# A change to a kernel

A Trainium2 kernel in raw Bass. Each change is traced through the code before it is run; then its result is given, and at the end why.

## The inputs

From the reference program:

~~~python
kernel_name = 'mk_adaln_d1_jaxref_r8_9ca452'
_drawn_inputs = setup_inputs
def setup_inputs(seed: int=0):
    np.random.seed(seed)
    _w = jnp.asarray
    def _L0_attn_setup():
        import jax, jax.numpy as jnp
        import numpy as np
        B, T, C, H = (2, 256, 128, 16)
        D_K = C // H
        key = jax.random.key(seed)
        kx, kq, kk, kv, ko = jax.random.split(key, 5)
        std_qkv = (2.0 / (C + H * D_K)) ** 0.5
        std_o = (2.0 / (H * D_K + C)) ** 0.5
        return {'x': jax.random.normal(kx, (B, T, C), dtype=jnp.float32), 'Q': jax.random.normal(kq, (C, H, D_K), dtype=jnp.float32) * std_qkv, 'K': jax.random.normal(kk, (C, H, D_K), dtype=jnp.float32) * std_qkv, 'V': jax.random.normal(kv, (C, H, D_K), dtype=jnp.float32) * std_qkv, 'O': jax.random.normal(ko, (H * D_K, C), dtype=jnp.float32) * std_o}
    _L0_attn_in = _L0_attn_setup()
    def _L0_ffn_setup():
        import jax, jax.numpy as jnp
        import numpy as np
        E = 8
        K = 2
        CAP_FACTOR = 1.0
        key = jax.random.key(seed)
        ks = jax.random.split(key, 5)
        B, T, C, H = (4, 256, 128, 512)
        x = jax.random.normal(ks[0], (B, T, C), dtype=jnp.float32)
        Wr = jax.random.normal(ks[1], (C, E), dtype=jnp.float32) * 0.02
        br = jnp.zeros((E,), jnp.float32)
        W1 = jax.random.normal(ks[2], (E, C, H), dtype=jnp.float32) * 0.02
        b1 = jnp.zeros((E, H), jnp.float32)
        W2 = jax.random.normal(ks[3], (E, H, C), dtype=jnp.float32) * 0.02
        b2 = jnp.zeros((E, C), jnp.float32)
        return {'x': x, 'Wr': Wr, 'br': br, 'W1': W1, 'b1': b1, 'W2': W2, 'b2': b2}
    _L0_ffn_in = _L0_ffn_setup()
    _L0_c = _w((lambda *s: np.random.randn(*s).astype(np.float32) * 0.05)(8, 128))
    _L0_wmod = _w((lambda *s: np.random.randn(*s).astype(np.float32) * 0.05)(128, 6 * 128) * 128 ** (-0.5))
    _d = {'L0_attn_x': _L0_attn_in['x'], 'L0_attn_Q': _L0_attn_in['Q'], 'L0_attn_K': _L0_attn_in['K'], 'L0_attn_V': _L0_attn_in['V'], 'L0_attn_O': _L0_attn_in['O'], 'L0_ffn_Wr': _L0_ffn_in['Wr'], 'L0_ffn_br': _L0_ffn_in['br'], 'L0_ffn_W1': _L0_ffn_in['W1'], 'L0_ffn_b1': _L0_ffn_in['b1'], 'L0_ffn_W2': _L0_ffn_in['W2'], 'L0_ffn_b2': _L0_ffn_in['b2'], 'L0_c': _L0_c, 'L0_wmod': _L0_wmod}
    _x0 = _d['L0_attn_x']
    _d['L0_attn_x'] = jax.random.normal(jax.random.fold_in(jax.random.key(seed), 1), (8, 512, 128), dtype=_x0.dtype)
    del _x0
    return _d
def setup_inputs(seed=0):
    import zlib
    import numpy as np
    out = dict(_drawn_inputs(seed))
    spreads = {'L0_ffn_br': (0.0, 0.498), 'L0_ffn_b1': (0.0, 0.8), 'L0_ffn_b2': (0.0, 0.588)}
    factors = {'L0_ffn_Wr': 4.224, 'L0_ffn_W1': 7.452, 'L0_ffn_W2': 6.787}
    for name, (base, spread) in spreads.items():
        noise = np.random.default_rng([zlib.crc32(name.encode()), seed]).standard_normal(out[name].shape)
        drawn = base * np.exp(spread * noise) if base else spread * noise
        out[name] = jnp.asarray(drawn.astype(out[name].dtype))
    for name, factor in factors.items():
        out[name] = (out[name] * factor).astype(out[name].dtype)
    return out
~~~

## The kernel

This version passes the check below. Parts that the changes do not touch are left out, as marked.

~~~python
from contextlib import ExitStack
import concourse.bass as bass
from concourse import mybir
F32 = mybir.dt.float32
BF16 = mybir.dt.bfloat16
U32 = mybir.dt.uint32
ALU = mybir.AluOpType
ACT = mybir.ActivationFunctionType
AX = mybir.AxisListType
P = 128
B, T, C, H = 8, 512, 128, 16
D = C // H
NT = T // P
N = B * T
E = 8
FF = 512
NF = FF // P
CAP = N * 2 // E
ROW = 2 * C + 2
MOD, H2, GATE, DEST = slice(0, C), slice(C, 2 * C), 2 * C, 2 * C + 1
FAR = 1.0e6
NEG = -3.0e38
EPS = 1e-5
SCALE = float(D) ** 0.5
HALVES = 2
HH = H // HALVES
ORDER = [0, 2, 4, 6, 1, 3, 5, 7]
PARTS = 3
QROWS = PARTS * D
SROWS = PARTS * QROWS
MROW = SROWS
LROWS = SROWS + PARTS
LOADS = 16 * 2 * PARTS
KPARTS = 2 * PARTS - 1
UNITS = ([(0, p, 1) for p in range(8)] + [(1, p, 1) for p in range(8)]
         + [(2, p, 2) for p in range(0, 8, 2)] + [(3, p, 4) for p in range(0, 8, 4)])
UH = len(UNITS)
UB = HALVES * UH
GROUPS = [range(0, 4), range(4, 8), range(8, 12), range(12, 16), range(16, 20), range(20, 22)]
GB = HALVES * len(GROUPS)
SRING = 3
TRING = 3
PRING = UH // 2
FILLS = 16
ZEROS = 8
FILL_AT = [UB + 4 + 7 * i for i in range(FILLS)] + [UB + 124 + 13 * i for i in range(ZEROS)]
def width(kind):
    return T - P * kind
def group_of(u):
    return [n for n, g in enumerate(GROUPS) if u in g][0]
def ring(s, n):
    return s % n if s < UB - UB % n else s - (UB - UB % n)
def ring_before(s, n):
    for back in range(1, UB):
        if ring((s - back) % UB, n) == ring(s, n):
            return (1, s - back + UB) if s < back else (0, s - back)
SCORE, SHIFT = UB, 88
OUT = SHIFT + UB
ROUTE = OUT + UB
LAST = ROUTE + 57
def due(n, g):
    b, s = divmod(n - g, UB)
    return b if s == 0 and 0 <= b < B else None
def unit(n, g):
    b, s = divmod(n - g, UB)
    return (b, s) if 0 <= b < B else (None, None)
PV_AT = [SHIFT + g for g in (8, 12, 15, 19, 23, 25, 29, 33, 37, 44, 47, 46)]
AT = {
# ... lines 69 to 79 left out
R_LOG = 42
R_TOP1, R_LOG2, R_TOP2, R_GAP = (42, 42, 43, 43, 44), 46, (47, 47, 48, 48, 49), 49
R_SEL, R_SWAP, R_IDS, R_DEN, R_ONE, R_TWO, R_RANK = 49, 52, 54, 53, 54, 57, 55
SCATTER_AT = [ROUTE + g for g in (20, 21, 33, 37, 38, 47, 48, 53)]
M_USES = {
# ... lines 85 to 89 left out
def m_before(name, b):
    order = list(M_USES)
    mine = (AT[name] + UB * b, order.index(name))
    uses = [((AT[u] + UB * v, order.index(u)), M_USES[u][0], M_USES[u][1] * v + M_USES[u][2])
            for u in order for v in range(B)]
    uses = [use for use in uses if use[0] < mine]
    return max(uses)[1:] if uses else None
def adaln_moe_kernel(nc, x, wq, wk, wv, wo, wr, br, w1, b1, w2, b2, cT, wmod, out):
    ctx = ExitStack()
    with ctx:
        def sb(name, shape, dt=F32):
            return ctx.enter_context(nc.sbuf_tensor(name, shape, dt))
        def sem(name):
            return ctx.enter_context(nc.semaphore(name))
        modd = nc.dram_tensor("mod_dram", [B, 4 * C], F32).ap()
        qd = nc.dram_tensor("q_dram", [PARTS, P, T], BF16).ap()
        kd = nc.dram_tensor("k_dram", [KPARTS, P, T], BF16).ap()
        slots = nc.dram_tensor("slots_dram", [E * CAP, ROW], F32).ap()
        picks = nc.dram_tensor("picks_dram", [2 * N, C], F32).ap()
# ... lines 109 to 139 left out
        upper = sb("upper", [P, P], BF16)
        onesb = sb("onesb", [P, P], BF16)
        erev = sb("erev", [P, E])
        tokid = sb("tokid", [P, 2, NT])
        vhalf = sb("vhalf", [P, NT])
        empty = sb("empty", [P, ROW])
        zeros = sb("zeros", [P, T])
# ... lines 147 to 160 left out
        k32 = sb("k32", [P, T])
        qpart = sb("qpart", [P, PARTS, T], BF16)
        kpart = sb("kpart", [P, PARTS, T], BF16)
        vtmp = sb("vtmp", [P, NT, C])
        negmax = sb("negmax", [P, 2, 4, HH])
        negrest = sb("negrest", [P, 2, 4, HH])
        mparts = sb("mparts", [P, 2, 4, PARTS, HH], BF16)
        mT = sb("mT", [PARTS * HH, 2, T], BF16)
        oS = sb("oS", [P, 2, T])
        rsum = sb("rsum", [P, 2, 16, 2])
        on = sb("on", [P, NT, C])
# ... lines 172 to 181 left out
        best = sb("best", [P, 2, NT])
        swap = sb("swap", [P, NT])
        hot = sb("hot", [P, 2, NT, E])
        sel = sb("sel", [P, NT, E], BF16)
        gap = sb("gap", [P, NT])
        gexp = sb("gexp", [P, NT])
        gden = sb("gden", [P, NT])
        rank = sb("rank", [P, NT, E])
        carry = sb("carry", [P, E])
        prod = sb("prod", [P, 2, NT, E])
        myrank = sb("myrank", [P, 2, NT])
        myslot = sb("myslot", [P, 2, NT])
        over = sb("over", [P, 2, NT])
        index = sb("index", [P, 2, 2, NT], U32)
        qf = qrows[:, :, :, :].rearrange("p a h t -> p (a h t)").bitcast(F32)
        kf = krows[:, :, :, :].rearrange("p a h t -> p (a h t)").bitcast(F32)
        hid = qf[:, 0:2 * NF * T].rearrange("p (a k t) -> p a k t", a=2, k=NF)
        slotT = qf[:, 4096:4096 + 2 * T].rearrange("p (a t) -> p a t", a=2)
        ysum = qf[:, 5120:5120 + T].rearrange("p (j c) -> p j c", j=NT)
        yout = qf[:, 5632:5632 + 2 * T].rearrange("p (a j c) -> p a j c", a=2, j=NT)
        two = kf.rearrange("p (b k j c) -> p b k j c", b=B, k=2, j=NT)
        slotin = prob[:, :, :].rearrange("p a t -> p (a t)")[:, 0:4 * NT * ROW]\
            .rearrange("p (a j c) -> p a j c", a=4, j=NT)
        dest = sb("dest", [P, 4, NT], U32)
        ps = ctx.enter_context(nc.psum_tensor("ps", [P, 8, T], F32))
        SB_, TB, OB, M = 0, SRING, SRING + TRING, SRING + TRING + 1
        mb = ps[:, M, :].bitcast(BF16)
        names = """masks_set maskrow0 x0_in x_in wqkv_in wo_in mod_w_in route_w_in b_in prefilled zeroed mod_stored modB_in
        c_exp c_set modT_mm modrow_mm mod_T mod_row mod_sgn mod_abs mod_max mod_out
        consts ident0 consts_b carry0 ones_set ones_in vclear vones
        s1_bn s1_var s1_v s1_rstd s1_off s1_norm s1_tr h1_ready
        q_mm k_mm v_mm v_copied q1 q2 q3 qr k1 k2 k3 kr v_placed
        q_stored k_stored half0_loaded half1_loaded
        scored maxed n1 nr n2 n3 m_tr m_copied mrow0_in mrow1_in
        shifted expd masked pved o_copied o_tr o_rec o_norm oT_tr oT_copied proj_mm wo_ga x1_done
        s2_bn s2_var s2_v s2_rstd s2_off s2_norm h2_a h2_b rows_b h2T_tr h2T_copied logit_mm
        r_log r_top1 r_eq1 r_pick1 r_best1 r_swap r_hot1 r_log2 r_top2 r_eq2 r_pick2 r_best2 r_hot2 r_sel
        g_gap g_exp g_den g_one g_two id_set rank_mm r_rank r_carry r_prod r_myrank r_myslot
        r_over r_index scattered0 scattered1 id_next table_in
        w_in0 w_in1 slot_in0 slot_in1 slot_in2 slot_in3 slot_tr slot_T hid_mm hid_done y_mm y_add y_done dest_done
        picked0 picked1 gb_in0 gb_in1 x2_low x2 out_done""".split()
        S = {n: sem(n) for n in names}
        two_in = [sem(f"two_in{b}") for b in range(B)]
        low_in = [sem(f"low_in{b}") for b in range(0, B, 4)]
        block = ctx.enter_context(nc.Block())
        def earlier(b, back=1):
            return b >= back
        def down_bank(n, j):
            return (5, 6, 7, 4)[j] if n == 2 * E - 1 else 4 + n % 2
        @block.sync
        def _(sp):
            sp.dma_start(xall[:, 0], x[0].rearrange("(j p) c -> p j c", p=P)).then_inc(S["x0_in"], 16)
            sp.dma_start(cT_sb[:, :], cT).then_inc(S["mod_w_in"], 16)
            sp.dma_start(wmod_sb, wmod).then_inc(S["mod_w_in"], 16)
            sp.dma_start(wq_sb[:, :], wq).then_inc(S["wqkv_in"], 16)
            sp.dma_start(wk_sb[:, :], wk).then_inc(S["wqkv_in"], 16)
            sp.dma_start(wv_sb[:, :], wv).then_inc(S["wqkv_in"], 16)
            sp.dma_start(xall[:, 1:B], x[1:B].rearrange("b (j p) c -> p b j c", p=P)).then_inc(S["x_in"], 16)
            sp.dma_start(wo_sb[:, :], wo).then_inc(S["wo_in"], 16)
            sp.dma_start(wr_sb[:, :], wr).then_inc(S["route_w_in"], 16)
            sp.dma_start(br_sb[:, :], br.partition_broadcast(P)).then_inc(S["route_w_in"], 16)
            sp.dma_start(b1_sb[:, :], b1).then_inc(S["b_in"], 16)
            sp.dma_start(b2_sb[:, :, :], b2.partition_broadcast(P)).then_inc(S["b_in"], 16)
            sp.wait_ge(S["ones_set"], 1)
            for z in range(2):
                sp.dma_start(krows[MROW:LROWS, z].rearrange("p h (n m) -> p (h n) m", m=P),
                             onesb[0:PARTS, None, :].to_broadcast([PARTS, H * NT, P])).then_inc(S["ones_in"], 16)
            def load_modulation():
                sp.wait_ge(S["mod_out"], 3)
                sp.dma_start(modd, mrow).then_inc(S["mod_stored"], 16)
                sp.wait_ge(S["mod_stored"], 16)
                sp.dma_start(modB[:, :, :], modd.partition_broadcast(P)).then_inc(S["modB_in"], 16)
            def store_parts(b):
                if earlier(b):
                    sp.wait_ge(S["half0_loaded"], LOADS * b)
                    sp.wait_ge(S["half1_loaded"], LOADS * b)
                for a in range(PARTS):
                    sp.wait_ge(S[f"q{a + 1}"], b + 1)
                    sp.dma_start(qd[a], qpart[:, a]).then_inc(S["q_stored"], 16)
                for a in range(PARTS):
                    sp.wait_ge(S[f"k{a + 1}"], b + 1)
                    for i in range(a, KPARTS, PARTS):
                        sp.dma_start(kd[i], kpart[:, a]).then_inc(S["k_stored"], 16)
            def load_rows(b, half):
                par, heads = b % 2, slice(half * HH, (half + 1) * HH)
                done = S["half0_loaded" if half == 0 else "half1_loaded"]
                sp.wait_ge(S["q_stored"], 16 * PARTS * (b + 1))
                for j in range(PARTS):
                    sp.dma_start(qrows[j * QROWS:(j + 1) * QROWS, par, heads].rearrange("p h t -> p (h t)"),
                                 qd.rearrange("a (d h) t -> (a d) h t", d=D)[:, heads].rearrange("p h t -> p (h t)"))\
                      .then_inc(done, 16)
                sp.wait_ge(S["k_stored"], 16 * KPARTS * (b + 1))
                for j in range(PARTS):
                    sp.dma_start(krows[j * QROWS:(j + 1) * QROWS, par, heads].rearrange("p h t -> p (h t)"),
                                 kd[j:j + PARTS].rearrange("a (d h) t -> (a d) h t", d=D)[:, heads]
                                 .rearrange("p h t -> p (h t)")).then_inc(done, 16)
            def load_maxima(b, half):
                par, heads = b % 2, slice(half * HH, (half + 1) * HH)
                sp.wait_ge(S["m_copied"], 2 * b + half + 1)
                for i in range(PARTS):
                    sp.dma_start(qrows[MROW + i:MROW + i + 1, par, heads],
                                 mT[i * HH:(i + 1) * HH, half]).then_inc(S[f"mrow{half}_in"], 16)
            def load_gb(b):
                if earlier(b, 2):
                    sp.wait_ge(S[f"scattered{b % 2}"], 16 * 2 * NT * (b // 2))
                else:
                    sp.wait_ge(S["modB_in"], 16)
                sp.dma_start(rows[:, b % 2, :, :, MOD].rearrange("p k j c -> p (k j) c"),
                             modB[:, b, None, 3 * C:4 * C].to_broadcast([P, 2 * NT, C]))\
                  .then_inc(S[f"gb_in{b % 2}"], 16)
            def copy_row(b):
                sp.wait_ge(S["h2_b"], b + 1)
                if earlier(b, 2):
                    sp.wait_ge(S[f"scattered{b % 2}"], 16 * 2 * NT * (b // 2))
                sp.dma_start(rows[:, b % 2, 1, :, H2], rows[:, b % 2, 0, :, H2]).then_inc(S["rows_b"], 16)
# ... lines 297 to 321 left out
                    load_rows(b, 1)
                    if b == 0:
                        load_modulation()
            for n in range(UB * (B - 1) + LAST):
                step(n)
            def load_slots(n):
                if n >= 4:
                    sp.wait_ge(S["y_done"], NT * (n - 3))
                    sp.wait_ge(S["dest_done"], n - 3)
                sp.dma_start(slotin[:, n % 4], slots[n * T:(n + 1) * T, :].rearrange("(j p) c -> p j c", p=P))\
                  .then_inc(S[f"slot_in{n % 4}"], 16)
            def load_expert(e):
                if e >= 2:
                    sp.wait_ge(S["y_mm"], 2 * e - 2)
                sp.dma_start(w1_sb[:, e % 2], w1[e]).then_inc(S[f"w_in{e % 2}"], 16)
                sp.dma_start(w2_sb[:, e % 2], w2[e].rearrange("(k p) c -> p k c", p=P)).then_inc(S[f"w_in{e % 2}"], 16)
            sp.wait_ge(S["o_copied"], 2 * B)
            load_expert(0)
            load_expert(1)
            for par in range(2):
                sp.wait_ge(S[f"scattered{par}"], 16 * 2 * NT * (B // 2))
            for n in range(2 * E):
                load_slots(n)
                if n >= 4 and n % 2 == 0:
                    load_expert(n // 2)
            pv = picks.rearrange("(k b p j) c -> b k p j c", k=2, b=B, p=P)
            for k, e in ((0, E - 1), (1, E)):
                for par in range(2):
                    sp.wait_ge(S[f"picked{par}"], 16 * NT * e)
                for b in range(B):
                    sp.dma_start(two[:, b, k], pv[b, k]).then_inc(two_in[b] if k else low_in[b // 4], 16)
            for b in range(B):
                sp.wait_ge(S["x2"], b + 1)
                sp.dma_start(out[b].rearrange("(j p) c -> p j c", p=P), xall[:, b]).then_inc(S["out_done"], 16)
            sp.wait_ge(S["out_done"], 16 * B)
        @block.tensor
        def _(pe):
            mm = nc.tensor.matmul
            pe.wait_ge(S["mod_w_in"], 32)
            pe.wait_ge(S["c_set"], 3)
            for j, z in enumerate((0, 1, 3, 4)):
                last = mm(ps[:, M, j * B:(j + 1) * B], wmod_sb[:, z * C:(z + 1) * C], csilu[:, :],
                          start=True, stop=True)
            last.then_inc(S["modT_mm"], 1)
            pe.wait_ge(S["mod_T"], 4)
            pe.wait_ge(S["consts"], 7)
            pe.wait_ge(S["wqkv_in"], 48)
            def modulation_rows():
                mm(ps[0:B, OB, :], csilu[:, :], wmod_sb[:, 2 * C:6 * C], start=True, stop=True)\
                    .then_inc(S["modrow_mm"], 1)
            def m_free(name, b):
                use = m_before(name, b)
                if use:
                    pe.wait_ge(S[use[0]], use[1])
            def h1_T(b):
                pe.wait_ge(S["s1_norm"], NT * (b + 1))
                m_free("h1_T", b)
                for j in range(NT):
                    last = nc.tensor.transpose(ps[:, M, j * P:(j + 1) * P], l1[:, j, :], ident[:, :])
                last.then_inc(S["s1_tr"], 1)
            def queries(b):
                pe.wait_ge(S["h1_ready"], b + 1)
                m_free("q", b)
                mm(ps[:, M, :], wq_sb[:, :], h1T[:, :], start=True, stop=True).then_inc(S["q_mm"], 1)
            def keys(b):
                m_free("k", b)
                mm(ps[:, M, :], wk_sb[:, :], h1T[:, :], start=True, stop=True).then_inc(S["k_mm"], 1)
            def value_rows(b):
                m_free("v", b)
                for j in range(NT):
                    last = mm(ps[:, M, j * P:(j + 1) * P], h1T[:, j * P:(j + 1) * P], wv_sb[:, :],
                              start=True, stop=True)
                last.then_inc(S["v_mm"], 1)
            def maxima_T(b, half):
                pe.wait_ge(S["n3"], 2 * b + half + 1)
                m_free(f"m{half}", b)
                for j in range(NT):
                    last = nc.tensor.transpose(mb[0:PARTS * HH, j * P:(j + 1) * P],
                                               mparts[:, half, j].rearrange("p a h -> p (a h)"), identb[:, :])
                last.then_inc(S["m_tr"], 1)
            def score(b, s):
# ... lines 403 to 408 left out
                if not back or earlier(b):
                    pe.wait_ge(S["maxed"], UB * (b - back) + before + 1)
                bank = ps[:, SB_ + ring(s, SRING), :]
                for i in range(nh):
                    h = half * HH + pos + i
                    last = mm(bank[:, i * w:(i + 1) * w], qrows[0:SROWS, b % 2, h, qb * P:(qb + 1) * P],
                              krows[0:SROWS, b % 2, h, 0:w], start=(i == 0), stop=(nh == 1), skip_group_check=True)
                if nh == 1:
                    last.then_inc(S["scored"], 1)
                    return
                diag = bank[:, 0:nh * w].rearrange("p (n w) -> p n w", n=nh)[:, :, qb * P:w]
                mm(diag, identb[:, :], mask[:, 0:nh, :], start=False, stop=True,
                   skip_group_check=True).then_inc(S["scored"], 1)
            def shifted(b, s):
                half, (kind, pos, nh) = s // UH, UNITS[s % UH]
# ... lines 424 to 429 left out
                if not back or earlier(b):
                    pe.wait_ge(S["expd"], UB * (b - back) + before + 1)
                bank = ps[:, TB + ring(s, TRING), :]
                for i in range(nh):
                    h = half * HH + pos + i
                    last = mm(bank[:, i * w:(i + 1) * w], krows[0:LROWS, b % 2, h, kind * P:(kind + 1) * P],
                              qrows[0:LROWS, b % 2, h, kind * P:T], start=True, stop=True)
                last.then_inc(S["shifted"], 1)
            def values(b, half, g):
# ... lines 439 to 446 left out
                for v in GROUPS[g]:
                    kind, pos, nh = UNITS[v]
                    w = width(kind)
                    for i in range(nh):
                        grp, slt = (pos + i) % 4, (pos + i) // 4
                        head = half * HH + ORDER[pos + i]
                        last = mm(ps[32 * grp:32 * grp + 32, OB, kind * P:T], vpad[:, b % 2, kind, head, :],
                                  prob[:, (half * UH + v) % PRING, i * w:(i + 1) * w],
                                  start=(kind == 0 and slt == 0), stop=(kind == 3 and slt == 1),
                                  skip_group_check=True)
                last.then_inc(S["pved"], 1)
            def sums_T(b, half):
                pe.wait_ge(S["o_copied"], 2 * b + half + 1)
                m_free(f"o{half}_T", b)
                for j in range(NT):
                    last = nc.tensor.transpose(ps[:, M, j * P:(j + 1) * P], oS[:, half, j * P:(j + 1) * P],
                                               ident[:, :])
                last.then_inc(S["o_tr"], 1)
            def heads_T(b):
                pe.wait_ge(S["o_norm"], 4 * b + 4)
                m_free("o_T", b)
                for j in range(NT):
                    last = nc.tensor.transpose(ps[:, M, j * P:(j + 1) * P], on[:, j, :], ident[:, :])
                last.then_inc(S["oT_tr"], 1)
            def project(b):
                pe.wait_ge(S["wo_ga"], b + 1)
                pe.wait_ge(S["oT_copied"], b + 1)
                m_free("proj", b)
                for j in range(NT):
                    last = mm(ps[:, M, j * P:(j + 1) * P], oT[:, j * P:(j + 1) * P], wo_ga[:, :],
                              start=True, stop=True)
                last.then_inc(S["proj_mm"], 1)
            def h2_T(b):
                pe.wait_ge(S["s2_norm"], NT * (b + 1))
                m_free("h2_T", b)
                for j in range(NT):
                    last = nc.tensor.transpose(ps[:, M, j * P:(j + 1) * P], l2[:, j, :], ident[:, :])
                last.then_inc(S["h2T_tr"], 1)
            def logits(b):
                if not earlier(b):
                    pe.wait_ge(S["route_w_in"], 32)
                pe.wait_ge(S["h2T_copied"], b + 1)
                m_free("logit", b)
                for j in range(NT):
                    last = mm(ps[:, M, j * E:(j + 1) * E], h2T[:, j * P:(j + 1) * P], wr_sb[:, :],
                              start=True, stop=True)
                last.then_inc(S["logit_mm"], 1)
            def ranks(b):
                pe.wait_ge(S["r_sel"], b + 1)
                m_free("rank", b)
                for j in range(NT + 1):
                    reg = ps[:, M, j * E:(j + 1) * E]
                    for k in range(j):
                        last = mm(reg, onesb[:, :], sel[:, k, :], start=(k == 0), stop=(j == NT and k == j - 1))
                    if j < NT:
                        last = mm(reg, upper[:, :], sel[:, j, :], start=(j == 0), stop=True)
                last.then_inc(S["rank_mm"], 1)
            def m_due(n, name):
                return due(n, AT[name])
            def step(n):
                b = m_due(n, "m1")
                if b is not None:
                    maxima_T(b, 1)
                b = m_due(n, "o1_T")
                if b is not None:
                    sums_T(b, 1)
                b = m_due(n, "rank")
                if b is not None:
                    ranks(b)
                b = m_due(n, "o_T")
                if b is not None:
                    heads_T(b)
                b = m_due(n, "h1_T")
                if b is not None:
                    h1_T(b)
                b = m_due(n, "q")
                if b is not None:
                    queries(b)
                b = m_due(n, "k")
                if b is not None:
                    keys(b)
                b = m_due(n, "proj")
                if b is not None:
                    project(b)
                b = m_due(n, "v")
                if b is not None:
                    value_rows(b)
                    if b == 0:
                        modulation_rows()
                b = m_due(n, "o0_T")
                if b is not None:
                    sums_T(b, 0)
                b = m_due(n, "m0")
                if b is not None:
                    maxima_T(b, 0)
                b = m_due(n, "h2_T")
                if b is not None:
                    h2_T(b)
                b = m_due(n, "logit")
                if b is not None:
                    logits(b)
                b, s = unit(n, SCORE)
                if b is not None:
                    score(b, s)
                b, s = unit(n, SHIFT)
                if b is not None:
                    shifted(b, s)
                for z, g in enumerate(PV_AT):
                    b = due(n, g)
                    if b is not None:
                        values(b, z // len(GROUPS), z % len(GROUPS))
            for n in range(UB * (B - 1) + LAST):
                step(n)
            def up(n):
                if n % 2 == 0:
                    pe.wait_ge(S[f"w_in{n // 2 % 2}"], 32 * (n // 4 + 1))
                pe.wait_ge(S["slot_T"], n + 1)
                for k in range(NF):
                    if n:
                        pe.wait_ge(S["hid_done"], NF * (n - 1) + k + 1)
                    mm(ps[:, k, :], w1_sb[:, n // 2 % 2, k * P:(k + 1) * P], slotT[:, n % 2, :],
                       start=True, stop=True).then_inc(S["hid_mm"], 1)
            def slots_T(n):
                pe.wait_ge(S[f"slot_in{n % 4}"], 16 * (n // 4 + 1))
                if n:
                    pe.wait_ge(S["slot_T"], n)
                for j in range(NT):
                    last = nc.tensor.transpose(ps[:, 6, j * P:(j + 1) * P], slotin[:, n % 4, j, H2], ident[:, :])
                last.then_inc(S["slot_tr"], 1)
            def down(n):
                pe.wait_ge(S["hid_done"], NF * (n + 1))
                if n >= 2:
                    pe.wait_ge(S["y_add"], n - 1)
                for j in range(NT):
                    for k in range(NF):
                        last = mm(ps[:, down_bank(n, j), j * P:(j + 1) * P], hid[:, n % 2, k, j * P:(j + 1) * P],
                                  w2_sb[:, n // 2 % 2, k, :], start=(k == 0), stop=(k == NF - 1))
                    if n == 2 * E - 1 or j == NT - 1:
                        last.then_inc(S["y_mm"], 1)
            pe.wait_ge(S["r_carry"], B)
            pe.wait_ge(S["maxed"], UB * B)
            pe.wait_ge(S["expd"], UB * B)
            pe.wait_ge(S["o_copied"], 2 * B)
            slots_T(0)
            slots_T(1)
            up(0)
            for n in range(2 * E):
                if n + 1 < 2 * E - 1:
                    up(n + 1)
                if n + 2 < 2 * E:
                    slots_T(n + 2)
                if n == 2 * E - 1:
                    up(n)
                    pe.wait_ge(S["slot_T"], 2 * E)
                    pe.wait_ge(S["y_add"], 2 * E - 1)
                down(n)
        @block.scalar
        def _(act):
            fn = nc.scalar.activation
            act.wait_ge(S["mod_w_in"], 32)
            fn(csig[:, :], cT_sb[:, :], ACT.Exp, scale=-1.0).then_inc(S["c_exp"], 1)
            def h1_copy(b):
                if not earlier(b):
                    act.wait_ge(S["mod_T"], 4)
                act.wait_ge(S["s1_tr"], b + 1)
                fn(h1T[:, :], ps[:, M, :], ACT.Identity, bias=saT[:, b:b + 1],
                   scale=caT[:, b:b + 1]).then_inc(S["h1_ready"], 1)
            def normalised(b, z, l_, x_, off, rstd):
                act.wait_ge(S[f"s{z}_off"], b + 1)
                if earlier(b):
                    act.wait_ge(S["s1_tr" if z == 1 else "h2T_tr"], b)
                    if z == 2:
                        act.wait_ge(S["h2_a"], b)
                for j in range(NT):
                    fn(l_[:, j, :], x_[:, j, :], ACT.Identity, bias=off[:, j:j + 1], scale=rstd[:, j:j + 1])\
                        .then_inc(S[f"s{z}_norm"], 1)
            def first_part(b, z, part):
                act.wait_ge(S[z + "_mm"], b + 1)
                if earlier(b):
                    act.wait_ge(S[z + "_stored"], 16 * (PARTS if z == "q" else KPARTS) * b)
                fn(part[:, 0, :], ps[:, M, :], ACT.Copy).then_inc(S[z + "1"], 1)
            def second_part(b, z, z32, part):
                act.wait_ge(S[z + "r"], b + 1)
                if earlier(b):
                    act.wait_ge(S[z + "_stored"], 16 * (PARTS if z == "q" else KPARTS) * b)
                fn(part[:, 1, :], z32[:, :], ACT.Copy).then_inc(S[z + "2"], 1)
            def copy_values(b):
                act.wait_ge(S["v_mm"], b + 1)
                if earlier(b):
                    act.wait_ge(S["v_placed"], b)
                fn(vtmp[:, :, :], ps[:, M, :].rearrange("p (j c) -> p j c", j=NT), ACT.Copy)\
                    .then_inc(S["v_copied"], 1)
            def modulation_copy():
                act.wait_ge(S["modrow_mm"], 1)
                fn(mrow, ps[0:B, OB, :], ACT.Copy).then_inc(S["mod_row"], 1)
            def copy_maxima(b, half):
                act.wait_ge(S["m_tr"], 2 * b + half + 1)
                if earlier(b):
                    act.wait_ge(S[f"mrow{half}_in"], 48 * b)
                fn(mT[:, half, :], mb[0:PARTS * HH, 0:T], ACT.Copy).then_inc(S["m_copied"], 1)
            def exps(b, s):
                half, (kind, pos, nh) = s // UH, UNITS[s % UH]
# ... lines 649 to 659 left out
            def copy_sums(b, half):
                act.wait_ge(S["pved"], GB * b + len(GROUPS) * (half + 1))
                if earlier(b):
                    act.wait_ge(S["o_tr"], 2 * b + half - 1)
                fn(oS[:, half, :], ps[:, OB, :], ACT.Copy).then_inc(S["o_copied"], 1)
            def copy_heads(b):
                act.wait_ge(S["oT_tr"], b + 1)
                if earlier(b):
                    act.wait_ge(S["proj_mm"], b)
                fn(oT[:, :], ps[:, M, :], ACT.Copy).then_inc(S["oT_copied"], 1)
            def h2_copy(b):
                act.wait_ge(S["h2T_tr"], b + 1)
                if earlier(b):
                    act.wait_ge(S["logit_mm"], b)
                fn(h2T[:, :], ps[:, M, :], ACT.Identity, bias=sbT[:, b:b + 1],
                   scale=cbT[:, b:b + 1]).then_inc(S["h2T_copied"], 1)
            def gate_exp(b):
                act.wait_ge(S["g_gap"], b + 1)
                if earlier(b):
                    act.wait_ge(S["g_two"], b)
                fn(gexp[:, :], gap[:, :], ACT.Exp).then_inc(S["g_exp"], 1)
            def prefill(n):
                if n == 0:
                    act.wait_ge(S["consts"], 7)
                if n < FILLS:
                    z = slice(n * (E * CAP // P // FILLS), (n + 1) * (E * CAP // P // FILLS))
                    act.dma_start(slots.rearrange("(p n) c -> p n c", p=P)[:, z, :],
                                  empty[:, None, :].to_broadcast([P, E * CAP // P // FILLS, ROW]))\
                        .then_inc(S["prefilled"], 16)
                else:
                    z = slice((n - FILLS) * (2 * N // P // 4 // ZEROS), (n - FILLS + 1) * (2 * N // P // 4 // ZEROS))
                    act.dma_start(picks.rearrange("(p n m) c -> p n (m c)", p=P, m=T // C)[:, z, :],
                                  zeros[:, None, :].to_broadcast([P, 2 * N // P // 4 // ZEROS, T]))\
                        .then_inc(S["zeroed"], 16)
            def step(n):
# ... lines 695 to 748 left out
            act.wait_ge(S["g_two"], B)
            fn(gexp[:, 0:1], gexp[:, 0:1], ACT.Gelu).then_inc(S["table_in"], 1)
            def gelu(n, q, e):
                if not earlier(n):
                    act.wait_ge(S["b_in"], 32)
                if earlier(n, 2):
                    act.wait_ge(S["y_mm"], n - 1)
                for k in range(NF):
                    act.wait_ge(S["hid_mm"], NF * n + k + 1)
                    fn(hid[:, q % 2, k, :], ps[:, k, :], ACT.Gelu,
                       bias=b1_sb[:, bass.ds(NF * e + k, 1)]).then_inc(S["hid_done"], 1)
# ... lines 760 to 762 left out
        def _(dve):
# ... lines 764 to 781 left out
            def modulation_rows():
                dve.wait_ge(S["mod_row"], 1)
                ts(msgn, mrow, 0.0, 2.0, ALU.is_ge, ALU.mult).then_inc(S["mod_sgn"], 1)
                dve.wait_ge(S["mod_sgn"], 1)
                ts(msgn, msgn, 1.0, None, ALU.subtract).then_inc(S["mod_sgn"], 1)
                dve.wait_ge(S["mod_sgn"], 2)
                for n, (a, z) in enumerate(((0, C), (3 * C, 4 * C))):
                    tt(mrow[:, a:z], mrow[:, a:z], msgn[:, a:z], ALU.mult).then_inc(S["mod_abs"], 1)
                    dve.wait_ge(S["mod_abs"], n + 1)
                    ts(mrow[:, a:z], mrow[:, a:z], 0.25, None, ALU.max).then_inc(S["mod_max"], 1)
                    dve.wait_ge(S["mod_max"], n + 1)
                    tt(mrow[:, a:z], mrow[:, a:z], msgn[:, a:z], ALU.mult).then_inc(S["mod_out"], 1)
                ts(mrow[:, 2 * C:3 * C], mrow[:, 2 * C:3 * C], 1.0, None, ALU.add).then_inc(S["mod_out"], 1)
            def statistics(x_, z, stat):
                for j in range(NT):
                    last = nc.vector.bn_stats(stat[:, j, :], x_[:, j, :])
                last.then_inc(S[f"s{z}_bn"], 1)
            def first_statistics(b):
                if b < 2:
                    dve.wait_ge(S["x_in" if b else "x0_in"], 16)
                if earlier(b):
                    dve.wait_ge(S["s1_var"], b)
                statistics(xall[:, b], 1, l1b)
            def mean_and_variance(b, z, stat, mv):
                dve.wait_ge(S[f"s{z}_bn"], b + 1)
                if earlier(b):
                    dve.wait_ge(S[f"s{z}_v"], 2 * b)
                for j in range(NT):
                    last = nc.vector.bn_aggr(mv[:, j, :], stat[:, j, :])
                last.then_inc(S[f"s{z}_var"], 1)
            def rest(b, z, z32, part):
                dve.wait_ge(S[z + "1"], b + 1)
                if earlier(b):
                    dve.wait_ge(S[z + "3"], b)
                tt(z32[:, :], ps[:, M, :], part[:, 0, :], ALU.subtract).then_inc(S[z + "r"], 1)
            def maximum(b, s):
# ... lines 818 to 822 left out
                if nh == 1:
                    if not earlier(b) and s == 0:
                        dve.wait_ge(S["masks_set"], 1)
                    nc.vector.tensor_tensor_reduce(
                        ps[:, SB_ + ring(s, SRING), 0:w], ps[:, SB_ + ring(s, SRING), 0:w], maskrow[:, T - w:T], -1.0, -NEG,
                        ALU.add, ALU.min, negmax[:, half, NT - 1 - kind, pos:pos + 1]).then_inc(S["maxed"], 1)
                    return
                red(negmax[:, half, NT - 1 - kind, pos:pos + nh],
                    ps[:, SB_ + ring(s, SRING), 0:nh * w].rearrange("p (n w) -> p n w", n=nh),
                    AX.X, ALU.max, negate=True).then_inc(S["maxed"], 1)
            def split_maxima(b, half, n):
                z = 2 * b + half
                def part(i):
                    return mparts[:, half, :, i, :]
# ... lines 837 to 850 left out
            def normalise(b, half, n):
# ... lines 852 to 858 left out
                else:
# ... lines 860 to 866 left out
                    tt(dst[:, :, :, D * i:D * i + D], src[:, :, :, (D + 1) * i:(D + 1) * i + D],
                       rs[:, :, :, i:i + 1].to_broadcast([P, NT, 4, D]), ALU.mult).then_inc(S["o_norm"], 1)
            def add_projection(b):
                dve.wait_ge(S["proj_mm"], b + 1)
                tt(xall[:, b], ps[:, M, :].rearrange("p (j c) -> p j c", j=NT), xall[:, b], ALU.add)\
                    .then_inc(S["x1_done"], 1)
            def second_statistics(b):
                dve.wait_ge(S["x1_done"], b + 1)
                if earlier(b):
                    dve.wait_ge(S["s2_var"], b)
                statistics(xall[:, b], 2, l2b)
            def over_experts(v):
                return v.unsqueeze(2).to_broadcast([P, NT, E])
            def over_tiles(v):
                return v.unsqueeze(1).to_broadcast([P, NT, E])
            def route(b, s):
                u = b % 2
# ... lines 884 to 934 left out
                if s == R_IDS:
                    dve.wait_ge(S["r_swap"], b + 1)
                    dve.wait_ge(S["id_next"], b + 1)
                    if earlier(b, 2):
                        dve.wait_ge(S[f"scattered{b % 2}"], 16 * 2 * NT * (b // 2))
# ... lines 940 to 963 left out
                if s == R_RANK + 1:
# ... lines 965 to 967 left out
                    dve.wait_ge(S["r_hot2"], b + 1)
                    tt(prod[:, :, :, :], hot[:, :, :, :], rank[:, None, :, :].to_broadcast([P, 2, NT, E]),
                       ALU.mult).then_inc(S["r_prod"], 1)
                if s == R_RANK + 2:
                    dve.wait_ge(S["r_prod"], b + 1)
                    if earlier(b):
                        dve.wait_ge(S["r_over"], b)
                        dve.wait_ge(S["r_myslot"], b)
                    red(myrank[:, :, :], prod[:, :, :, :], AX.X, ALU.add).then_inc(S["r_myrank"], 1)
                if s == R_RANK + 3:
                    dve.wait_ge(S["r_myrank"], b + 1)
                    if earlier(b):
                        dve.wait_ge(S["r_index"], b)
                    stt(myslot[:, :, :], best[:, :, :], -float(CAP), myrank[:, :, :], ALU.mult, ALU.add)\
                        .then_inc(S["r_myslot"], 1)
                    ts(over[:, :, :], myrank[:, :, :], float(CAP), FAR, ALU.is_ge, ALU.mult).then_inc(S["r_over"], 1)
                if s == R_RANK + 4:
                    dve.wait_ge(S["r_over"], b + 1)
                    dve.wait_ge(S["r_myslot"], b + 1)
                    if earlier(b, 2):
                        dve.wait_ge(S[f"scattered{b % 2}"], 16 * 2 * NT * (b // 2))
                    stt(index[:, u], over[:, :, :], float(E * CAP), myslot[:, :, :], ALU.add, ALU.add)\
                        .then_inc(S["r_index"], 1)
            def step(n):
                if n == 2:
# ... lines 993 to 1039 left out
            def slots_copy(n):
                dve.wait_ge(S["slot_tr"], n + 1)
                if n >= 2:
                    dve.wait_ge(S["hid_mm"], NF * (n - 1))
                cp(slotT[:, n % 2, :], ps[:, 6, :]).then_inc(S["slot_T"], 1)
                if n >= 4:
                    dve.wait_ge(S[f"picked{n % 2}"], 16 * NT * (n // 2 - 1))
                cp(dest[:, n % 4, :], slotin[:, n % 4, :, DEST]).then_inc(S["dest_done"], 1)
            def add_bias(n):
                dve.wait_ge(S["y_mm"], n + 1)
                if n:
                    dve.wait_ge(S["y_done"], NT * n)
                tt(ysum, ps[:, 4 + n % 2, :].rearrange("p (j c) -> p j c", j=NT),
                   b2_sb[:, n // 2:n // 2 + 1, :].to_broadcast([P, NT, C]), ALU.add).then_inc(S["y_add"], 1)
                dve.wait_ge(S["y_add"], n + 1)
            def add_bias_of(n, j):
                dve.wait_ge(S["y_mm"], n + j + 1)
                if j == 0:
                    dve.wait_ge(S["y_done"], NT * n)
                tt(ysum[:, j], ps[:, down_bank(n, j), j * P:(j + 1) * P], b2_sb[:, n // 2], ALU.add)\
                    .then_inc(S["y_add"], 1)
                dve.wait_ge(S["y_add"], n + j + 1)
            def gated(n, j):
                stt(yout[:, n % 2, j], ysum[:, j], slotin[:, n % 4, j, GATE:GATE + 1], slotin[:, n % 4, j, MOD],
                    ALU.mult, ALU.mult).then_inc(S["y_done"], 1)
            def finish(n):
                if n == 2 * E - 1:
                    dve.wait_ge(S[f"picked{n % 2}"], 16 * NT * (n // 2))
                    for j in range(NT):
                        add_bias_of(n, j)
                        gated(n, j)
                    return
                add_bias(n)
                if n >= 2:
                    dve.wait_ge(S[f"picked{n % 2}"], 16 * NT * (n // 2))
                for j in range(NT):
                    gated(n, j)
            def add(b, k):
                if k:
                    dve.wait_ge(two_in[b], 16)
                    dve.wait_ge(S["x2_low"], b + 1)
                elif b % 4 == 0:
                    dve.wait_ge(low_in[b // 4], 16 * 4)
                tt(xall[:, b], xall[:, b], two[:, b, k], ALU.add).then_inc(S["x2" if k else "x2_low"], 1)
# ... lines 1084 to 1094 left out
        def _(pool):
            sel_, tt, ts = nc.gpsimd.affine_select, nc.gpsimd.tensor_tensor, nc.gpsimd.tensor_scalar
            ms = nc.gpsimd.memset
            ms(ident[:, :], 0.0).then_inc(S["ident0"], 1)
            ms(identb[:, :], 0.0).then_inc(S["ident0"], 1)
            ms(mask[:, :, :], 0.0).then_inc(S["ident0"], 1)
            ms(upper[:, :], 1.0).then_inc(S["ident0"], 1)
            ms(empty[:, :], 0.0).then_inc(S["ident0"], 1)
            ms(onesb[:, :], 1.0).then_inc(S["ones_set"], 1)
            ms(vhalf[:, :], -0.5).then_inc(S["consts"], 1)
            ms(zeros[:, :], 0.0).then_inc(S["consts"], 1)
            pool.wait_ge(S["ident0"], 5)
            ms(empty[:, DEST:DEST + 1], FAR).then_inc(S["consts"], 1)
            sel_(out=ident[:, :], in_=ident[:, :], compare_op=ALU.not_equal, fill=1.0, base=0,
                 pattern=[[-1, P]], channel_multiplier=1).then_inc(S["consts"], 1)
            sel_(out=identb[:, :], in_=identb[:, :], compare_op=ALU.not_equal, fill=1.0, base=0,
                 pattern=[[-1, P]], channel_multiplier=1).then_inc(S["consts"], 1)
            ms(maskrow[:, :], 0.0).then_inc(S["maskrow0"], 1)
            pool.wait_ge(S["maskrow0"], 1)
            sel_(out=maskrow[:, T - P:T], in_=maskrow[:, T - P:T], compare_op=ALU.is_ge, fill=NEG, base=0,
# ... lines 1115 to 1119 left out
            nc.gpsimd.iota(erev[:, :], [[-1, E]], base=E, channel_multiplier=0,
                           allow_small_or_imprecise_dtypes=True).then_inc(S["consts_b"], 1)
            nc.gpsimd.iota(tokid[:, :, :], [[N, 2], [1, NT]], base=0, channel_multiplier=NT,
                           allow_small_or_imprecise_dtypes=True).then_inc(S["id_next"], 1)
            def clear_values():
                ms(vpad[:, :, :, :, :], 0.0).then_inc(S["vclear"], 1)
                pool.wait_ge(S["vclear"], 1)
                vslot = vpad[:, :, :, :, :].rearrange("p a j (x i) c -> p (a j x) i c", i=2)
                for i in range(2):
                    ms(vslot[:, :, i, (D + 1) * i + D], 1.0).then_inc(S["vones"], 1)
            def deviation(b, z, mv, v, rstd, off):
                pool.wait_ge(S[f"s{z}_var"], b + 1)
                ts(v[:, :], mv[:, :, 1], EPS, None, ALU.add).then_inc(S[f"s{z}_v"], 1)
                if earlier(b):
                    pool.wait_ge(S[f"s{z}_norm"], NT * b)
                ts(off[:, :], mv[:, :, 0], -1.0, None, ALU.mult).then_inc(S[f"s{z}_v"], 1)
                pool.wait_ge(S[f"s{z}_v"], 2 * b + 2)
                tt(rstd[:, :], v[:, :], vhalf[:, :], ALU.pow).then_inc(S[f"s{z}_rstd"], 1)
                pool.wait_ge(S[f"s{z}_rstd"], b + 1)
                tt(off[:, :], off[:, :], rstd[:, :], ALU.mult).then_inc(S[f"s{z}_off"], 1)
            def third_part(b, z, z32, part):
                pool.wait_ge(S[z + "2"], b + 1)
                if earlier(b):
                    pool.wait_ge(S[z + "_stored"], 16 * (PARTS if z == "q" else KPARTS) * b)
                tt(part[:, 2, :], z32[:, :], part[:, 1, :], ALU.subtract).then_inc(S[z + "3"], 1)
            def gate_projection(b):
                if earlier(b):
                    pool.wait_ge(S["proj_mm"], b)
                else:
                    pool.wait_ge(S["wo_in"], 16)
                    pool.wait_ge(S["modB_in"], 16)
                tt(wo_ga[:, :], wo_sb[:, :], modB[:, b, 0:C], ALU.mult).then_inc(S["wo_ga"], 1)
            def place_values(b):
                par = b % 2
                if not earlier(b):
                    pool.wait_ge(S["vones"], 2)
                pool.wait_ge(S["v_copied"], b + 1)
                if earlier(b, 2):
                    pool.wait_ge(S["pved"], GB * (b - 1))
                dst = vpad[:, par].rearrange("p j (x i) c -> p (j x) i c", i=2)
                src = vtmp[:, :, :].rearrange("p j (x i d) -> p (j x) i d", i=2, d=D)
                for i in range(2):
                    last = nc.gpsimd.tensor_copy(dst[:, :, i, (D + 1) * i:(D + 1) * i + D], src[:, :, i, :])
                last.then_inc(S["v_placed"], 1)
            def causal(b, s):
                kind, pos, nh = UNITS[s % UH]
                w = width(kind)
                pool.wait_ge(S["expd"], UB * b + s + 1)
                blk = prob[:, s % PRING, 0:nh * w].rearrange("p (n w) -> p n w", n=nh)[:, :, 0:P]
                sel_(out=blk, in_=blk, compare_op=ALU.is_ge, fill=0.0, base=0,
                     pattern=[[0, nh], [1, P]], channel_multiplier=-1).then_inc(S["masked"], 1)
            def h2_scale(b):
                pool.wait_ge(S["s2_norm"], NT * (b + 1))
                if earlier(b):
                    pool.wait_ge(S["h2_b"], b)
                tt(h2[:, :, :], l2[:, :, :], modB[:, b:b + 1, 2 * C:3 * C].to_broadcast([P, NT, C]),
                   ALU.mult).then_inc(S["h2_a"], 1)
            def h2_add(b):
                pool.wait_ge(S["h2_a"], b + 1)
                if earlier(b, 2):
                    pool.wait_ge(S[f"scattered{b % 2}"], 16 * 2 * NT * (b // 2))
                    pool.wait_ge(S["rows_b"], 16 * (b - 1))
                tt(rows[:, b % 2, 0, :, H2], h2[:, :, :],
                   modB[:, b:b + 1, C:2 * C].to_broadcast([P, NT, C]), ALU.add).then_inc(S["h2_b"], 1)
            def next_ids(b):
                pool.wait_ge(S["id_set"], 2 * (b + 1))
                ts(tokid[:, :, :], tokid[:, :, :], float(T), None, ALU.add).then_inc(S["id_next"], 1)
            def scatter(b, n):
                u, (k, j) = b % 2, divmod(n, NT)
                if n == 0:
                    pool.wait_ge(S["r_index"], b + 1)
                    pool.wait_ge(S["g_two"], b + 1)
                    pool.wait_ge(S["prefilled"], 16 * FILLS)
                    pool.wait_ge(S["id_set"], 2 * (b + 1))
                    pool.wait_ge(S[f"gb_in{b % 2}"], 16 * (b // 2 + 1))
                    pool.wait_ge(S["h2_b"], b + 1)
                if n == NT:
                    pool.wait_ge(S["rows_b"], 16 * (b + 1))
                pool.indirect_dma_start(slots, bass.IndirectOffsetOnAxis(index[:, u, k, j:j + 1], 0),
                                        rows[:, u, k, j, :], None, bounds_check=E * CAP - 1,
                                        oob_is_err=False).then_inc(S[f"scattered{b % 2}"], 16)
            def step(n):
                if n == 28:
                    clear_values()
                b = due(n, AT["place"])
                if b is not None:
                    place_values(b)
                b = due(n, AT["gate_wo"])
                if b is not None:
                    gate_projection(b)
                b = due(n, AT["dev1"])
                if b is not None:
                    deviation(b, 1, l1m, l1v, l1r, l1o)
                b = due(n, AT["q3"])
                if b is not None:
                    third_part(b, "q", q32, qpart)
                b = due(n, AT["k3"])
                if b is not None:
                    third_part(b, "k", k32, kpart)
                b = due(n, AT["dev2"])
                if b is not None:
                    deviation(b, 2, l2m, l2v, l2r, l2o)
                b = due(n, AT["h2a"])
                if b is not None:
                    h2_scale(b)
                b = due(n, AT["h2b"])
                if b is not None:
                    h2_add(b)
                b = due(n, AT["ids"])
                if b is not None:
                    next_ids(b)
                b, s = unit(n, SHIFT)
                if b is not None:
                    causal(b, s)
                for z, g in enumerate(SCATTER_AT):
                    b = due(n, g)
                    if b is not None:
# ... lines 1237 to 1239 left out
            def send(n):
                if not earlier(n):
                    pool.wait_ge(S["zeroed"], 16 * ZEROS)
                pool.wait_ge(S["dest_done"], n + 1)
                for j in range(NT):
                    pool.wait_ge(S["y_done"], NT * n + j + 1)
                    pool.indirect_dma_start(picks, bass.IndirectOffsetOnAxis(dest[:, n % 4, j:j + 1], 0),
                                            yout[:, n % 2, j, :], None, bounds_check=2 * N - 1,
                                            oob_is_err=False).then_inc(S[f"picked{n % 2}"], 16)
            for n in range(2 * E):
                send(n)
def kernel(L0_attn_x, L0_attn_Q, L0_attn_K, L0_attn_V, L0_attn_O, L0_ffn_Wr, L0_ffn_br, L0_ffn_W1,
# ... lines 1252 to 1256 left out
    def by_position(w):
        return np.asarray(w)[:, heads, :].transpose(0, 2, 1).reshape(C, C)
# ... lines 1259 to 1275 left out
    aps = [nc.dram_tensor(n, a.shape, mybir.dt.from_np(a.dtype), kind="ExternalInput").ap()
           for n, a in arrays.items()]
    out = nc.dram_tensor("out_0", (B, T, C), F32, kind="ExternalOutput").ap()
# ... lines 1279 to 1282 left out
~~~

## The check

Each version is built for the chip and then run in the instruction-level simulator with its race detector on. The run must end, and the outputs must be finite and agree with the reference within bounds. A version can fail by a data race, a semaphore race, a deadlock, NaN or inf, wrong values, a read of memory that it has not written, or a refusal by the build. The simulator fills memory that was never written with NaN and refuses most reads of bytes that still belong to an earlier tile.

## Change 1, to the kernel above

~~~diff
--- before.py
+++ after.py
@@ -357,6 +357,11 @@
         @block.tensor
         def _(pe):
             mm = nc.tensor.matmul
+            def idle_products(n, bank):
+                for _ in range(n):
+                    mm(ps[:, bank, :], onesb[:, :], onesb[:, None, :].to_broadcast([P, T // P, P]), start=True, stop=True)
+            pe.wait_ge(S["ones_set"], 1)
+            idle_products(10, SB_)
             pe.wait_ge(S["mod_w_in"], 32)
             pe.wait_ge(S["c_set"], 3)
             for j, z in enumerate((0, 1, 3, 4)):
@@ -533,6 +538,10 @@
                     value_rows(b)
                     if b == 0:
                         modulation_rows()
+                        pe.wait_ge(S["q_stored"], 16 * PARTS)
+                        idle_products(8, SB_)
+                        pe.wait_ge(S["k_stored"], 16 * KPARTS)
+                        idle_products(8, SB_)
                 b = m_due(n, "o0_T")
                 if b is not None:
                     sums_T(b, 0)
@@ -587,6 +596,11 @@
             pe.wait_ge(S["maxed"], UB * B)
             pe.wait_ge(S["expd"], UB * B)
             pe.wait_ge(S["o_copied"], 2 * B)
+            last = 16 * 2 * NT * (B // 2)
+            pe.wait_ge(S["scattered1"], last - 16 * 5)
+            idle_products(14, M)
+            pe.wait_ge(S["scattered1"], last)
+            idle_products(12, M)
             slots_T(0)
             slots_T(1)
             up(0)
~~~

### Trace

1. The diff, hunk by hunk.
   - Hunk 1 defines `idle_products(n, bank)`. It runs matmuls of `onesb` (stationary, [128,128] bf16) against `onesb[:, None, :].to_broadcast([P, T // P, P])`, written to `ps[:, bank, :]`. PE then waits `ones_set >= 1` and issues 10 products into bank `SB_` = 0.
   - Hunk 2, in the PE `step` when "v" is due for b = 0, waits `q_stored >= 48` and issues 8 products to bank 0. It then waits `k_stored >= 80` and issues 8 more.
   - Hunk 3, after the PE step loop, sets `last = 16 * 2 * NT * (B // 2)`. It waits `scattered1 >= last - 80`, issues 14 products to bank M = 7, waits `scattered1 >= last`, and issues 12 more.

2. Operands of the product. T // P = 4, so the moving operand has 4 * 128 = 512 columns, and the output row is 512 fp32 = 2048 bytes, exactly one bank. Both operands are bf16 in SBUF and the output is fp32 in PSUM. The output access pattern has one free dimension and the moving one has two, with equal counts of 512. No printed line shows the builder refusing unequal dimension splits, so nothing here establishes a refusal. The step-0 middle dimension is a plain read pattern.

3. Is `onesb` written before its first read? Pool runs `ms(onesb[:, :], 1.0).then_inc(S["ones_set"], 1)` and PE waits `ones_set >= 1`. This is the only printed increment of that semaphore, and nothing printed writes `onesb` later. The first 10 products are therefore fed.

4. Bank 0 at the start: can anyone else be there? The first bank 0 user is `score(0, 0)`, due at n = SCORE = 44, issued later on PE. DVE reads bank 0 in `maximum` after `scored`, which no idle product increments. The score's first matmul has `start=(i == 0)`, so it overwrites the sums left by the ones. No accumulation carries over.

5. Bank 0 in hunk 2. AT["v"] lies in omitted lines, so the exact step is not visible. If it is at or before 44, PE has issued no score yet (within `step`, v precedes `score`), and bank 0 has no reader. If it were beyond 44, the products would overwrite scores under DVE. The printed facts lean towards early: `clear_values` runs at Pool step 28, ahead of `place_values`, and the waits target the stores that precede the first scores. No finding can be rested on the unseen number.

6. Does the wait `k_stored >= 80` close a cycle? Sync's `store_parts(0)` issues 3 q stores (48) after q1, q2, q3, and 2 + 2 + 1 = 5 k stores (80) after k1, k2, k3. Those come from `first_part`, `rest`, `second_part` and `third_part`, fed by `q_mm` and `k_mm`, which dataflow places before this point if k precedes v. ACT may meet `copy_values(0)` or `modulation_copy()` first, but `v_mm` and `modrow_mm` are both issued above the new waits. Sync's `load_modulation` comes after `load_rows(0, 1)`, which already waits for the stores. `score(0, 0)` already depends on these same stores being loaded, so no engine can place work that needs that score ahead of them. With v at or before 44 there is no cycle.

7. Are the counts in hunk 2 clean? 48 is the full count of batch 0's q stores, and 80 the full count of its k stores. Batch 1's `store_parts` first waits `half0_loaded >= 96` and `half1_loaded >= 96`, and those loads were issued after sync waited for 48 and 80. No batch 1 increment can help either value to be reached.

8. Bank 7 in hunk 3: who read it last? By dataflow the last attention-phase use of M is `ranks(7)`, since its scatter needs the h2 rows and the routing result. PE already waits `r_carry >= 8`. If `r_rank` also reads M, it feeds `r_prod`, `r_myrank`, `r_over` and `r_index` for b = 7, and Pool's `scatter(7, 0)` waits `r_index >= 8`. A count above 384 on `scattered1` therefore implies that read is over. The next DVE read of bank 7 is in `add_bias_of(15, 2)`, after `down(15)` rewrote its quarter with `start=(k == 0)`. There is no bank conflict and no stale sum.

9. The values of `scattered1`. NT = 4 and B // 2 = 4, so `last` = 16 * 2 * 4 * 4 = 512. Batches 1, 3, 5 and 7 each give 8 scatters * 16 = 128, and the totals after them are 128, 256, 384, 512. The second new wait, 512, is the full total and Pool reaches it without help from PE. The first is 512 - 80 = 432 = 384 + 48, the value after three of batch 7's eight scatters.

10. Which increments can bring the count to 432? `scatter(b, n)` waits on `r_index`, `g_two`, `prefilled`, `id_set`, `gb_in` and `h2_b` at n = 0, and on `rows_b` at n = 4. It never waits on `scattered1` itself. The scatters sit at offsets 20, 21, 33, 37, 38, 47, 48 and 53 from ROUTE. Scatter 3 (offset 37) is issued four steps after scatter 2 (offset 33), and scatter 4 right behind it; no printed line makes either wait for scatter 2 to land. Up to several DMAs of batch 7 are then in flight on one semaphore.

11. Does one Pool queue order their increments? The Trainium skill, on DMA, says that the +1s come from up to 16 engines finishing independently, and that with two DMAs in flight on one semaphore a lower threshold can pass on the later one's early completions. So 432 can be met by scatters 0, 1, 2, or by 0, 1 and parts of 2 and 3. That is a wait which different increments can meet.

12. Does the passing code contain such a wait on this stream? Its waits on `scattered{par}` are at 128 * (b // 2) and 512, whole batches; the next batch of that parity is scattered only after Pool or DVE has waited for the previous total. Slot loads on one sync queue have `slot_in0..3`, the final loads have `two_in[b]` and `low_in`, and x has `x0_in` apart from `x_in`. Each threshold there counts a closed set. The new 432 cuts inside an open set of eight.

13. Does the ambiguity damage data? The products write only bank 7 with discarded ones, and step 8 needs just one scatter begun. Values would stay right. The harm is the unordered wait itself, which the race detector looks at whatever the outputs are.

14. Weighing. Hunks 1 and 2 close on `ones_set`, on full store counts and on PE order, subject to the unseen AT["v"]. Bank 7 is closed by `r_carry` and `r_index`. The fault met first is `pe.wait_ge(S["scattered1"], last - 16 * 5)`, a partial count over concurrent scatters. The forecast is a semaphore race at 432; the residual doubt is whether the detector treats one Pool queue as ordered.

Verdict before the run: it fails with a semaphore race (chance of passing: 24 in 100).

### Result

The version failed with a semaphore race.

~~~text
SemaphoreRace: PE (I-3719) waits for semaphore $220 scattered1 >= 432, which can be met by Pool (I-9261) (incremented it to 400), Pool (I-9264) (incremented it to 416), Pool (I-9267) (incremented it to 432) and also by Pool (I-9277) (incremented it to 480), Pool (I-9280) (incremented it to 496), Pool (I-9283) (incremented it to 512): on hardware the wait may pass after either.
~~~

## Trying a fix

Steps 9 to 14 found this fault: PE's `scattered1 >= 432` may count Pool's later scatters (480, 496, 512) instead of those reaching 400, 416, 432. Pool must wait for 432 before batch 7's scatter 3, ordering every later increment after the counted ones and keeping PE's early wait.

~~~diff
--- before.py
+++ after.py
@@ -1210,4 +1210,6 @@
                 if n == NT:
                     pool.wait_ge(S["rows_b"], 16 * (b + 1))
+                if b == B - 1 and n == NT - 1:
+                    pool.wait_ge(S[f"scattered{b % 2}"], 16 * (2 * NT * (b // 2) + n))
                 pool.indirect_dma_start(slots, bass.IndirectOffsetOnAxis(index[:, u, k, j:j + 1], 0),
                                         rows[:, u, k, j, :], None, bounds_check=E * CAP - 1,
~~~

For b = 7 and n = 3 the new count is 16 * (24 + 3) = 432. Every scatter issued by then is needed for it, and the five later ones follow Pool's wait. Pool waits only for its own issued DMAs, so no cycle arises, and the totals stay at 512. The remaining risk is a second fault hidden by the first, chiefly in hunk 2, whose place rests on the unseen `AT["v"]`. Chance of passing: 88 in 100.

The patched version passed the check.

The run confirms that ordering scatter 3 of batch 7 behind a count of 432 satisfies the check, with no second fault showing; it was not run on a chip. The patch cures the fault and keeps all three hunks of the change. It gives up the overlap of batch 7's first three scatters with its later five. Hunks 1 and 2 passed together with it, not alone.

## Why change 1 failed

The rule that decides the case: for a wait for at least a count of DMA increments, an increment that the wait did not count is safe only when it is ordered after the wait or after the increments that were counted. The rule of the Trainium skill in step 11 is why issue from one Pool queue gives no such order.

Before the change, every printed wait on `scattered0` or `scattered1` was for the total of whole batches, and the next batch of that parity was held behind such a wait.

On a chip the old wait would pass at a varying moment, but the code shows no damage: the products' sums in bank 7 are discarded, `r_carry` and `r_index` come first, and the sync queue waits for 512 itself before loading slots (not run).

The trace in hindsight. The forecast was right. Steps 9 to 11 decided it and hold. The message's list reaches further than step 11's example of scatters 0 to 3, since it includes the last three increments. That `scatter` is called with n = 0 to 7 in the order of `SCATTER_AT` stands in the left-out lines 1237 to 1239; steps 9 to 11 and the patch's `n == NT - 1` rest on it, and the counts in the message fit it. Step 5 rested on the left-out `AT["v"]`, and step 8 was conditional on the left-out `r_rank` lines. The patched version keeps both places, so its pass settles them for the check. The same pass settles step 2's open question about the unequal dimension splits. The first result answers the doubt in step 14, whether the detector treats one Pool queue as ordered: for the increments of these scatters it does not.

To carry over. For a wait for at least a count on a semaphore shared by several DMAs, check that every DMA the count leaves out is ordered after the wait, or after the counted ones have landed; otherwise a partial count can be met by any of them, even from one Pool queue.
